# A change to a kernel

A Trainium2 kernel in Tile for eight cores. Each change is traced through the code before it is run; then its result is given, and at the end why.

## The inputs

From the reference program:

~~~python
kernel_name = 'mk_metaformer_d2_conv_nhwc128_524ca1'
~~~

The reference program's inputs, by name, type and shape, before any split over the cores:

~~~text
x: bfloat16 [4, 64, 64, 128]
L0_conv_w_qkv: bfloat16 [128, 384]
L0_conv_w_out: bfloat16 [128, 128]
L0_conv_b_out: bfloat16 [128]
L0_ffn_W: bfloat16 [128, 128]
L0_ffn_V: bfloat16 [128, 128]
L0_ffn_gamma: bfloat16 [128]
L0_ffn_beta: bfloat16 [128]
L1_conv_in_proj_w: bfloat16 [512, 128]
L1_conv_conv_w: bfloat16 [256, 1, 3, 3]
L1_conv_conv_b: bfloat16 [256]
L1_conv_x_proj_w: bfloat16 [4, 40, 256]
L1_conv_dt_proj_w: bfloat16 [4, 256, 8]
L1_conv_dt_proj_b: bfloat16 [4, 256]
L1_conv_A_logs: bfloat16 [1024, 16]
L1_conv_Ds: bfloat16 [1024]
L1_conv_norm_g: bfloat16 [256]
L1_conv_norm_b: bfloat16 [256]
L1_conv_out_proj_w: bfloat16 [128, 256]
L1_ffn_gate_w: bfloat16 [64, 128]
L1_ffn_gate_b: bfloat16 [64]
L1_ffn_weight1: bfloat16 [64, 129, 512]
L1_ffn_weight2: bfloat16 [64, 513, 128]
~~~

## The kernel

This version passes the check below. Parts that the changes do not touch are left out, as marked.

~~~python
from concourse import mybir, bass
from concourse.libnrt import (
    TRN2_NUM_CORES_PER_NODE,
    PhysicalAddress,
    get_dma_mask_from_physical,
    logical_to_physical_core_id,
)
from concourse.masks import make_identity
DBG = False
F32 = mybir.dt.float32
BF = mybir.dt.bfloat16
ACT = mybir.ActivationFunctionType
ALU = mybir.AluOpType
AX = mybir.AxisListType
NODE = TRN2_NUM_CORES_PER_NODE
GROUPS = [list(range(8))]
L = 4096
H = 2048
NJ = 8
KROW = [0, 2, 1, 3]
SCORE_MAX = 60.0
GAIN_MAX = 1.1
def input_shard_spec():
    return {
        "x": (("core_a", "core_b"), None, None, None),
        "L1_ffn_weight1": (("core_a", "core_b", "hbm"), None, None),
        "L1_ffn_weight2": (("core_a", "core_b", "hbm"), None, None),
    }
def _phys(node_id_4):
    return [logical_to_physical_core_id(lg, node_id_4, trn_type="TRN2") for lg in range(NODE)]
def _engines(ps, pd, taken, count):
    free = get_dma_mask_from_physical(ps, pd) & ~taken
    mine = [e for e in range(16) if free >> e & 1][:count]
    assert len(mine) == count, (ps, pd, taken)
    return sum(1 << e for e in mine)
def exchange(tc, sends, outs, n_wait, stream=None):
    nc = tc.nc
    arms_alike = _phys(0) == _phys(1)
    with tc.collective(replica_groups=GROUPS, shared_outs=outs, sems=2, stream=stream) as cc:
        passed = cc.remote_sem_update_broadcast(cc.sems[1]).ins
        for arm in tc.SwitchCoreId([mybir.EngineType.Pool], n=NODE if arms_alike else 4 * NODE):
            phys = _phys(arm.node_id_4 & 1)
            me = arm.logical % 8
            ps = phys[arm.logical]
            taken, trs = 0, []
            for peer, src, dst, count in sends(me):
                pd = phys[arm.logical - me + peer]
                pa = PhysicalAddress.from_phys(pd)
                eng = _engines(ps, pd, taken, count)
                taken |= eng
                trs.append(
                    bass.RemoteDMATransfer(
                        dma_engine_mask=eng,
                        srcs=[src],
                        dsts=[bass.Dst(dst, rid=pa.rid, pnc=pa.pnc, write_sem=cc.sems[0].sem)],
                        alu_op=bass.HOSTGEN_ALU_COPY,
                    )
                )
            if trs:
                cc.remote_dma_fused(trs)
            n = n_wait(me) if callable(n_wait) else n_wait
            if callable(n_wait) and n:
                cc.wait_inc(cc.sems[0], n, acquire=outs)
        if not callable(n_wait):
            cc.wait_inc(cc.sems[0], n_wait, acquire=outs)
        cc.wait_inc(cc.sems[1], passed.remote_sem_inc(), acquire=outs)
def kernel(tc, ins, outs):
    nc = tc.nc
    V, S, G, T = nc.vector, nc.scalar, nc.gpsimd, nc.tensor
# ... lines 70 to 73 left out
    def dump(name, ap):
        if not DBG:
            return
        d = nc.dram_tensor("dbg_" + name, list(ap.shape), ap.dtype)
        nc.sync.dma_start(out=d[tuple(slice(None) for _ in ap.shape)], in_=ap)
    from contextlib import ExitStack
    es = ExitStack()
    with es:
        cst = es.enter_context(tc.sbuf_pool(name="cst", bufs=1))
        wts = es.enter_context(tc.sbuf_pool(name="wts", bufs=1))
        S.preload_act_table_set("natural_log_exp_and_others")
        def use_ln_exp(after):
            with tc.issue_after(after.ins):
                S.preload_act_table_set("natural_log_exp_and_others")
        identf = cst.tile([128, 128], F32, name="identf")
        make_identity(nc, identf[:])
        ident = cst.tile([128, 128], BF, name="ident")
        V.tensor_copy(ident[:], identf[:])
        jm = cst.tile([128, 128], BF, name="jm")
        V.memset(jm[:], 1.0 / 128)
        cen = cst.tile([128, 128], BF, name="cen")
        V.tensor_scalar(cen[:], identf[:], -1.0 / 128, None, ALU.add)
        jm2 = cst.tile([128, 128], BF, name="jm2")
        V.memset(jm2[:], 1.0 / 256)
        jn2 = cst.tile([128, 128], BF, name="jn2")
        V.memset(jn2[:], -1.0 / 256)
        cen2 = cst.tile([128, 128], BF, name="cen2")
        V.tensor_scalar(cen2[:], identf[:], -1.0 / 256, None, ALU.add)
        ones = cst.tile([128, 128], BF, name="ones")
        V.memset(ones[:], 1.0)
        onef = cst.tile([128, 1], F32, name="onef")
        V.memset(onef[:], 1.0)
        eps5 = cst.tile([128, 1], F32, name="eps5")
        V.memset(eps5[:], 1e-5)
        eps6 = cst.tile([128, 1], F32, name="eps6")
        V.memset(eps6[:], 1e-6)
        def load(name, shape, src, eng=None, dtype=BF):
            t = wts.tile(shape, dtype, name=name)
            (eng or nc.sync).dma_start(out=t[:], in_=src)
            return t
        big = es.enter_context(tc.sbuf_pool(name="big", bufs=1))
        yoth = big.tile([128, H], BF, name="yoth")
        x2own = big.tile([128, H], BF, name="x2own")
        sz = [big.tile([128, H], BF, name=f"sz{b}") for b in range(2)]
        ysb = big.tile([128, 2, H], BF, name="ysb")
        es12 = es.enter_context(ExitStack())
        bx1 = es12.enter_context(tc.sbuf_pool(name="bx1", bufs=1))
        x1oth = bx1.tile([128, H], BF, name="x1oth")
        x1own = bx1.tile([128, H], BF, name="x1own")
        xT = bx1.tile([128, H], BF, name="xT")
        xtok = bx1.tile([128, 32, 128], BF, name="xtok")
# ... lines 125 to 129 left out
        hm2 = cst.tile([128, 2], F32, name="hm2")
        V.memset(hm2[:, 0:1], -30000.0)
        V.memset(hm2[:, 1:2], 0.0)
        hmask = cst.tile([128, 1], F32, name="hmask")
# ... lines 134 to 143 left out
        win_n = wts.tile([128, 4, 128], BF, name="win_n")
# ... lines 145 to 149 left out
        cw_b = wts.tile([128, 2, 9], BF, name="cw_b")
# ... lines 151 to 153 left out
        cb_b = wts.tile([128, 2], BF, name="cb_b")
# ... lines 155 to 157 left out
        wbc_n = wts.tile([128, 2, 128], BF, name="wbc_n")
        wr_n = wts.tile([32, 2, 128], BF, name="wr_n")
# ... lines 160 to 163 left out
        wdt_n = wts.tile([128, 4, 4, 8], BF, name="wdt_n")
        V.memset(wdt_n[:], 0.0)
        dtb_b = wts.tile([128, 4], BF, name="dtb_b")
        alog_b = wts.tile([128, 4, 16], BF, name="alog_b")
        ds_b = wts.tile([128, 4], BF, name="ds_b")
# ... lines 169 to 176 left out
        ng_b = wts.tile([128, 2], BF, name="ng_b")
        nb_b = wts.tile([128, 2], BF, name="nb_b")
        wo_n = wts.tile([128, 256], BF, name="wo_n")
# ... lines 180 to 185 left out
        w1b_n = wts.tile([32, 128], BF, name="w1b_n")
        for e in range(8):
            nc.sync.dma_start(out=w1b_n[4 * e:4 * e + 4, :], in_=ins["L1_ffn_weight1"][e, 128, :].rearrange("(c p) -> c p", p=128))
        w1b = wts.tile([128, 32], F32, name="w1b")
        w2b_n = load("w2b_n", [8, 128], ins["L1_ffn_weight2"][:, 512, :])
        w2b = wts.tile([128, 8], F32, name="w2b")
        def tofp(name, src, shape):
            t = wts.tile(shape, F32, name=name)
            V.tensor_copy(t[:], src)
            return t
        bout = tofp("bout", bout_b[:], [128, 1])
        gamf = tofp("gamf", gam[:], [128, 1])
        betf = tofp("betf", bet[:], [128, 1])
        cwf = tofp("cwf", cw_b[:], [128, 2, 9])
        cbf = tofp("cbf", cb_b[:], [128, 2])
        dtbf = tofp("dtbf", dtb_b[:], [128, 4])
        ngf = tofp("ngf", ng_b[:], [128, 2])
        nbf = tofp("nbf", nb_b[:], [128, 2])
        gbf = tofp("gbf", gb_b[:], [64, 1])
        Am = wts.tile([128, 4, 16], F32, name="Am")
        dgc = wts.tile([128, 2, 9, 128], BF, name="dgc")
        for b in range(2):
            for t in range(9):
                G.tensor_scalar(dgc[:, b, t, :], ident[:], cwf[:, b, t:t + 1], None, ALU.mult)
        sel = wts.tile([64, 4, 128], BF, name="sel")
# ... lines 211 to 214 left out
        WT = wts.tile([128, 128], BF, name="WT")
        VT = wts.tile([128, 128], BF, name="VT")
        winT = wts.tile([128, 4, 128], BF, name="winT")
        wbcT = wts.tile([128, 2, 128], BF, name="wbcT")
        wrT = wts.tile([128, 2, 32], BF, name="wrT")
        wdtT = wts.tile([32, 4, 128], BF, name="wdtT")
        woT = wts.tile([128, 2, 128], BF, name="woT")
        gwT = wts.tile([128, 64], BF, name="gwT")
        sD = wts.tile([128, 1], F32, name="sD")
        dgD = wts.tile([128, 128], BF, name="dgD")
        def ln_cm(pool, ps, src, dst, n, eps):
            for c0 in range(0, n, 512):
                w = min(512, n - c0)
                sl = slice(c0, c0 + w)
                pc = ps.tile([128, 512], F32, name="pc", tag="b")
                T.matmul(pc[:, :w], cen[:], src[:, sl], start=True, stop=True)
                sq = pool.tile([128, 512], BF, name="sq", bufs=2)
                S.activation(sq[:, :w], pc[:, :w], ACT.Square)
                pv = ps.tile([128, 512], F32, name="pv", tag="b")
                T.matmul(pv[:, :w], jm[:], sq[:, :w], start=True, stop=True)
                lnv = pool.tile([128, 512], F32, name="lnv", bufs=2)
                S.activation(lnv[:, :w], pv[:, :w], ACT.Ln, bias=eps[:])
                S.activation(lnv[:, :w], lnv[:, :w], ACT.Exp, scale=-0.5)
                V.tensor_tensor(dst[:, sl], pc[:, :w], lnv[:, :w], ALU.mult)
        with ExitStack() as st:
            p1 = st.enter_context(tc.sbuf_pool(name="p1", bufs=1))
            QT = p1.tile([128, H], BF, name="QT")
            KT = p1.tile([128, L], BF, name="KT")
            Vt = p1.tile([128, 32, 128], BF, name="Vt")
            xnt = p1.tile([128, 32, 128], BF, name="xnt")
            xn = p1.tile([128, L], BF, name="xn")
            ps = st.enter_context(tc.psum_pool(name="psA", bufs=1))
            pb = st.enter_context(tc.sbuf_pool(name="p1b", bufs=1))
            def slot():
                return ps.tile([128, 2, 512], F32, name="sp", bufs=3)
            mv = p1.tile([128, 32, 2], F32, name="mv")
            nr = p1.tile([128, 32, 2], F32, name="nr")
            gram = ps.tile([128, 512], F32, name="av")
            for g in range(4):
                gs = slice(8 * g, 8 * g + 8)
                for j in range(8 * g, 8 * g + 8):
                    bs6 = p1.tile([128, 6], F32, name="bs6", bufs=8)
                    V.bn_stats(bs6[:], xtok[:, j, :])
                    V.bn_aggr(mv[:, j, :], bs6[:])
                S.activation(nr[:, gs, 0], mv[:, gs, 1], ACT.Ln, bias=eps6[:])
                S.activation(nr[:, gs, 0], nr[:, gs, 0], ACT.Exp, scale=-0.5)
                V.scalar_tensor_tensor(nr[:, gs, 1], mv[:, gs, 0], -1.0, nr[:, gs, 0], ALU.mult, ALU.mult)
                pt = slot()
                for j in range(8 * g, 8 * g + 8):
                    if j % 2:
                        S.activation(xnt[:, j, :], xtok[:, j, :], ACT.Identity, bias=nr[:, j, 1:2], scale=nr[:, j, 0:1])
                    else:
                        V.tensor_scalar(xnt[:, j, :], xtok[:, j, :], nr[:, j, 0:1], nr[:, j, 1:2], ALU.mult, ALU.add)
                    T.matmul(gram[:, 0:128], xnt[:, j, :], xnt[:, j, :], start=j == 0, stop=j == 31)
# ... lines 269 to 272 left out
            gs_ = p1.tile([128, 128], BF, name="gs_")
            V.tensor_copy(gs_[:], gram[:, 0:128])
            gw = ps.tile([128, 512], F32, name="den")
            T.matmul(gw[:, 0:256], gs_[:], wqkv[:, 0:256], start=True, stop=True)
            gp = p1.tile([128, 256], BF, name="gp")
# ... lines 278 to 280 left out
            qn = p1.tile([128, 2], F32, name="qn")
# ... lines 282 to 284 left out
            ksc = p1.tile([128, 1], F32, name="ksc")
            V.tensor_scalar(ksc[:], qn[:, 0:1], qn[:, 1:2], 10.0, ALU.mult, ALU.mult)
            def make_q(c):
                sl = slice(512 * c, 512 * c + 512)
                pq = slot()
                T.matmul(pq[:, 0, :], wqkv[:, 0:128], xn[:, sl], start=True, stop=True)
                V.tensor_scalar(QT[:, sl], pq[:, 0, :], ksc[:], None, ALU.mult)
            def make_kv(c):
                sl = slice(512 * c, 512 * c + 512)
                pk = slot()
                T.matmul(pk[:, 0, :], wqkv[:, 128:256], xn[:, sl], start=True, stop=True)
                for j in range(4):
                    T.matmul(pk[:, 1, 128 * j:128 * j + 128], xn[:, 512 * c + 128 * j:512 * c + 128 * j + 128], wqkv[:, 256:384], start=True, stop=True)
                V.tensor_copy(KT[:, sl], pk[:, 0, :])
                V.tensor_copy(Vt[:, 4 * c:4 * c + 4, :], pk[:, 1, :].rearrange("p (a b) -> p a b", a=4))
# ... lines 300 to 302 left out
            def make_xT(i):
                pt = slot()
                for j in range(8):
                    T.matmul(pt[:, j // 4, 128 * (j % 4):128 * (j % 4) + 128], xtok[:, 8 * i + j, :], ident[:], start=True, stop=True)
                V.tensor_copy(xT[:, 1024 * i:1024 * i + 1024], pt[:].rearrange("p a b -> p (a b)"))
            def trs(lst):
                pt = slot()
                for i, (dst, src, np_, nf) in enumerate(lst):
                    T.matmul(pt[:nf, i // 4, 128 * (i % 4):128 * (i % 4) + np_], src, ident[:np_, :np_], start=True, stop=True)
                for i, (dst, src, np_, nf) in enumerate(lst):
                    V.tensor_copy(dst, pt[:nf, i // 4, 128 * (i % 4):128 * (i % 4) + np_])
# ... lines 314 to 323 left out
            def rest():
                S.activation(Am[:], alog_b[:], ACT.Exp)
                V.tensor_scalar(Am[:], Am[:], -1.0, None, ALU.mult)
                V.tensor_reduce(sD[:], ds_b[:], AX.X, ALU.add)
                V.tensor_scalar(dgD[:], ident[:], sD[:], None, ALU.mult)
            extra[(1, 20)] = rest
            flags = p1.tile([128, 2], F32, name="flags")
            flagi = wts.tile([1, 2], mybir.dt.int32, name="flagi")
            def guard():
                mx = p1.tile([128, 2], F32, name="mx")
                V.tensor_reduce(mx[:, 0:1], QT[:], AX.X, ALU.max, apply_absolute_value=True)
                V.tensor_reduce(mx[:, 1:2], KT[:], AX.X, ALU.max, apply_absolute_value=True)
                bd = p1.tile([128, 2], F32, name="bd")
# ... lines 337 to 340 left out
                bh = p1.tile([128, 2, 128], F32, name="bh")
# ... lines 342 to 344 left out
                hsum = p1.tile([1, 8], F32, name="hsum")
# ... lines 346 to 352 left out
            def attend(qsl, qt, score_bias, x, fast_den=False):
                av = ps.tile([128, 512], F32, name="av")
                den = ps.tile([128, 512], F32, name="den")
                pend = []
                def flush(n_keep):
                    while len(pend) > n_keep:
                        kc, hp, pp, first, last = pend.pop(0)
                        for j in range(2):
                            h = 2 * hp + j
                            hs = slice(32 * h, 32 * h + 32)
                            h2 = (h + 2) % 4
                            T.matmul(av[hs, :], Vt[:, kc, hs], pp[:, j, :], start=first, stop=last, tile_position=(0, 32 * h))
                            T.matmul(den[32 * h2:32 * h2 + 32, :], ones[:, 0:32], pp[:, j, :], start=first, stop=last, tile_position=(0, 32 * h2))
                for kc in range(32):
# ... lines 367 to 377 left out
                    for hp in range(2):
                        pp = pb.tile([128, 2, 512], BF, name="pp", bufs=5)
# ... lines 380 to 383 left out
                avs = pb.tile([128, 512], F32, name="avs", bufs=2)
                dns = pb.tile([128, 512], F32, name="dns", bufs=2)
# ... lines 386 to 393 left out
                o = pb.tile([128, 512], BF, name="o", bufs=2)
                V.tensor_tensor(o[:], avs[:], dns[:], ALU.mult)
                return o
            def project(qsl, o):
                sp = slot()
                T.matmul(sp[:, 0, :], wout[:], o[:], start=True, stop=True)
                V.scalar_tensor_tensor(x1own[:, qsl], sp[:, 0, :], bout[:], xT[:, qsl], ALU.add, ALU.add)
# ... lines 401 to 409 left out
            with tc.If(bad_score == 1):
                Mneg = pb.tile([128, H], BF, name="Mneg")
                nmx = pb.tile([128, 128], BF, name="nmx")
                V.memset(nmx[:], 0.0)
                with tc.For_i(0, H, 128) as q0:
                    qb1 = pb.tile([128, 128], BF, name="qb1")
                    V.tensor_copy(qb1[:], QT[:, bass.ds(q0, 128)])
                    hm = pb.tile([128, 4, 8], F32, name="hm")
# ... lines 418 to 424 left out
                    hx = pb.tile([128, 4], F32, name="hx")
# ... lines 426 to 430 left out
                with tc.For_i(0, H, 512) as q0:
                    qb5 = pb.tile([128, 512], BF, name="qb5")
                    V.tensor_copy(qb5[:], QT[:, bass.ds(q0, 512)])
                    mb5 = pb.tile([128, 512], BF, name="mb5")
                    V.tensor_copy(mb5[:], Mneg[:, bass.ds(q0, 512)])
                    project(bass.ds(q0, 512), attend(bass.ds(q0, 512), qb5[:], mb5[:], lambda kc: None))
        def pair_ag(me):
            b, h = me - me % 2, me % 2
            return [(b + 1 - h, x1own[:], x1oth[:], 16)]
        exchange(tc, pair_ag, [x1oth[:]], 16)
        dump("x1", x1own[:])
        NC = NJ + H
        with tc.sbuf_pool(name="p2", bufs=1) as p2:
            stat = p2.tile([128, 2], F32, name="stat")
            stats = p2.tile([128, 8, 2], F32, name="stats")
            wx = p2.tile([128, NC], BF, name="wx")
            wxn = p2.tile([128, NC], BF, name="wxn")
            hal = p2.tile([128, NJ], BF, name="hal")
            with tc.psum_pool(name="ps2", bufs=8) as ps, tc.sbuf_pool(name="p2a", bufs=1) as pa_:
                tn = pa_.tile([128, H], BF, name="tn")
                ln_cm(pa_, ps, x1own, tn, H, eps5)
                bst = pa_.tile([128, 4, 6], F32, name="bst")
                for c in range(4):
                    pw = ps.tile([128, 512], F32, name="pw", tag="b")
# ... lines 455 to 458 left out
                m2 = pa_.tile([128, 1], F32, name="m2")
                V.tensor_tensor(m2[:], stat[:, 0:1], stat[:, 0:1], ALU.mult)
                V.tensor_tensor(stat[:, 1:2], stat[:, 1:2], m2[:], ALU.add)
                th = pa_.tile([128, NJ], BF, name="th")
                ln_cm(pa_, ps, x1oth[:, H - NJ:H], th, NJ, eps5)
                pw = ps.tile([128, 512], F32, name="pw", tag="b")
# ... lines 465 to 470 left out
            tot = p2.tile([128, 2], F32, name="tot")
            V.tensor_reduce(tot[:], stats[:].rearrange("p r f -> p f r"), AX.X, ALU.add)
            V.tensor_scalar(tot[:], tot[:], 0.125, None, ALU.mult)
            mm = p2.tile([128, 4], F32, name="mm")
# ... lines 475 to 484 left out
            ya = p2.tile([128, NC + 2], BF, name="ya")
            yb = p2.tile([128, NC + 2], BF, name="yb")
# ... lines 487 to 489 left out
            with tc.psum_pool(name="psR", bufs=8) as ps:
                cuts = [(0, NJ + 512)] + [(NJ + 512 * c, NJ + 512 * c + 512) for c in range(1, 4)]
                for it in range(NJ):
                    src, dst = (ya, yb) if it % 2 == 0 else (yb, ya)
                    for lo, hi in [(0, NJ)] + [(NJ + 512 * c, NJ + 512 * c + 512) for c in range(4)]:
                        pr = ps.tile([128, 512], F32, name="pr")
                        T.matmul(pr[:, 0:hi - lo], VT[:], src[:, lo:hi], start=True, stop=False)
                        T.matmul(pr[:, 0:hi - lo], ident[:], wxn[:, lo:hi], start=False, stop=True)
                        last = S.activation(dst[:, 1 + lo:1 + hi], pr[:, 0:hi - lo], ACT.Sigmoid)
            use_ln_exp(last)
            bad_gain = nc.values_load(flagi[0:1, 1:2], min_val=0, max_val=1)
            with tc.If(bad_gain == 1):
                with tc.psum_pool(name="psF", bufs=4) as ps, tc.sbuf_pool(name="pF", bufs=1) as pf_:
                    x1f = pf_.tile([128, L], BF, name="x1f")
                    V.tensor_copy(x1f[:, bass.ds(half * H, H)], x1own[:])
                    V.tensor_copy(x1f[:, bass.ds(H - half * H, H)], x1oth[:])
                    tn = pf_.tile([128, L], BF, name="tn")
                    ln_cm(pf_, ps, x1f, tn, L, eps5)
                    wxf = pf_.tile([128, L], F32, name="wxf")
                    for c in range(8):
                        pw = ps.tile([128, 512], F32, name="pw", tag="b")
                        T.matmul(pw[:], WT[:], tn[:, 512 * c:512 * c + 512], start=True, stop=True)
                        V.tensor_scalar(wxf[:, 512 * c:512 * c + 512], pw[:], mm[:, 2:3], mm[:, 3:4], ALU.mult, ALU.add)
                    yfull = pf_.tile([128, L], BF, name="yfull")
                    ycol = pf_.tile([128, 1], BF, name="ycol")
                    V.memset(ycol[:], 0.0)
                    with tc.For_i(0, L, 32) as t0:
                        wc = pf_.tile([128, 32], F32, name="wc")
                        V.tensor_copy(wc[:], wxf[:, bass.ds(t0, 32)])
                        yc = pf_.tile([128, 32], BF, name="yc")
                        for j in range(32):
                            pr = ps.tile([128, 512], F32, name="pr", tag="b")
                            T.matmul(pr[:, 0:1], VT[:], ycol[:] if j == 0 else yc[:, j - 1:j], start=True, stop=True)
                            S.activation(yc[:, j:j + 1], pr[:, 0:1], ACT.Sigmoid, bias=wc[:, j:j + 1])
                        V.tensor_copy(ycol[:], yc[:, 31:32])
                        V.tensor_copy(yfull[:, bass.ds(t0, 32)], yc[:])
                    V.tensor_copy(yown[:, 1 + NJ:1 + NC], yfull[:, bass.ds(half * H, H)])
                    last = S.activation(ycol[:], ycol[:], ACT.Copy)
                    use_ln_exp(last)
            V.tensor_tensor(x2own[:], x1own[:], yown[:, 1 + NJ:1 + NC], ALU.add)
        es12.close()
        bcd = nc.dram_tensor("bcd", [128, 2, H], BF)
        HC = H // 2
        with ExitStack() as st:
            p3 = st.enter_context(tc.sbuf_pool(name="p3", bufs=1))
            dts = [p3.tile([128, 2, H], BF, name=f"dt{k}") for k in range(4)]
            xcd = [p3.tile([128, 2, H], BF, name=f"xcd{i}") for i in range(2)]
            cbp = p3.tile([64, H], BF, name="cbp")
            def seq(t, odd, c):
                if odd:
                    return t.rearrange("p a (w g) -> p g a w", g=32)[:, 4 * c:4 * c + 4, :, :]
                return t.rearrange("p a j -> p j a")[:, 256 * c:256 * c + 256, :]
            def tok(t, odd):
                if odd:
                    return t.rearrange("p (g a w) -> p g a w", g=4, a=2)
                return t.rearrange("p (j a) -> p j a", a=2)
            with tc.psum_pool(name="ps3", bufs=8) as ps, tc.sbuf_pool(name="p3a", bufs=1) as pa_:
                xn3own = pa_.tile([128, H], BF, name="xn3own")
                xn3oth = pa_.tile([128, H], BF, name="xn3oth")
                ln_cm(pa_, ps, x2own, xn3own, H, eps6)
                def pair_xn(me):
                    b, h = me - me % 2, me % 2
                    return [(b + 1 - h, xn3own[:], xn3oth[:], 16)]
                exchange(tc, pair_xn, [xn3oth[:]], 16)
                xc1 = pa_.tile([128, L], BF, name="xc1")
                pads = [pa_.tile([128, 66, 66], BF, name=f"pad{b}") for b in range(2)]
                for b in range(2):
                    for e in (0, 65):
                        G.memset(pads[b][:, e:e + 1, :], 0.0)
                        G.memset(pads[b][:, :, e:e + 1], 0.0)
                for src, row0 in ((xn3own, 1 + 32 * half), (xn3oth, 33 - 32 * half)):
                    for b in (1, 0):
                        for c in range(4):
                            pi = ps.tile([128, 512], F32, name="pi", tag="b")
                            T.matmul(pi[:], winT[:, b, :], src[:, 512 * c:512 * c + 512], start=True, stop=True)
                            dst = pads[b][:, bass.ds(row0 + 8 * c, 8), 1:65]
                            if c % 2:
                                V.tensor_copy(dst, pi[:].rearrange("p (a b) -> p a b", a=8))
                            else:
                                S.activation(dst, pi[:].rearrange("p (a b) -> p a b", a=8), ACT.Copy)
                for b in (1, 0):
                    for c in range(8):
                        pi = ps.tile([128, 512], F32, name="pcv", tag="b")
                        for t in range(9):
                            dy, dx = t // 3, t % 3
                            T.matmul(pi[:], dgc[:, b, t, :], pads[b][:, 8 * c + dy:8 * c + dy + 8, dx:dx + 64], start=t == 0, stop=t == 8)
                        if b:
                            S.activation(xc1[:, 512 * c:512 * c + 512], pi[:], ACT.Silu, bias=cbf[:, b:b + 1])
                        else:
                            for o in range(2):
                                S.activation(seq(xcd[o][:], o, c), tok(pi[:], o), ACT.Silu, bias=cbf[:, b:b + 1])
                BCs = pa_.tile([128, 2, H], BF, name="BCs")
                dr = pa_.tile([32, L], BF, name="dr")
                for c in range(8):
                    sl = slice(512 * c, 512 * c + 512)
                    xcv = seq(xcd[0][:], 0, c)
                    pi = ps.tile([128, 512], F32, name="pbc", tag="b")
                    T.matmul(pi[:], wbcT[:, 1, :], xc1[:, sl], start=True, stop=False)
                    T.matmul(pi[:], wbcT[:, 0, :], xcv, start=False, stop=True)
                    S.activation(seq(BCs[0:64], 0, c), tok(pi[0:64, :], 0), ACT.Copy)
                    V.tensor_copy(seq(BCs[64:128], 1, c), tok(pi[64:128, :], 1))
                    pd = ps.tile([128, 512], F32, name="pdr", tag="b")
                    T.matmul(pd[:32, :], wrT[:, 1, :], xc1[:, sl], start=True, stop=False)
                    T.matmul(pd[:32, :], wrT[:, 0, :], xcv, start=False, stop=True)
                    V.tensor_copy(dr[:, sl], pd[:32, :])
                nc.sync.dma_start(out=bcd[:, :, :], in_=BCs[:])
                csh = pa_.tile([64, 2, H], BF, name="csh")
                for k in range(4):
# ... lines 598 to 601 left out
                for b in range(2):
                    for c in range(4):
                        sl = slice(512 * c, 512 * c + 512)
                        pz = ps.tile([128, 512], F32, name="pz", tag="b")
                        T.matmul(pz[:], winT[:, 2 + b, :], xn3own[:, sl], start=True, stop=True)
                        S.activation(sz[b][:, sl], pz[:], ACT.Silu)
                for k in (0, 2, 1, 3):
                    for c in range(8):
                        sl = slice(512 * c, 512 * c + 512)
                        pd = ps.tile([128, 512], F32, name="pdt", tag="b")
                        T.matmul(pd[:], wdtT[:, k, :], dr[:, sl], start=True, stop=True)
                        last = S.activation(seq(dts[k][:], k % 2, c), tok(pd[:], k % 2), ACT.Softplus, bias=dtbf[:, k:k + 1])
                use_ln_exp(last)
            with tc.psum_pool(name="psY", bufs=1) as ps, tc.sbuf_pool(name="p3b", bufs=1) as pb:
                yflat = ysb[:].rearrange("p a b -> p (a b)")
                carr = pb.tile([128, 16], BF, name="carr")
                per_k, units = {}, []
                for k in (0, 2, 1, 3):
                    for i, hf in enumerate((0, 1) if k < 2 else (1, 0)):
                        for n in range(16):
                            units.append(dict(k=k, i=i, hf=hf, n=n, fwd=k < 2, fp=k // 2, sp=1 - k // 2, js=slice(HC * hf, HC * hf + HC)))
                def prepare(k):
                    dtu = pb.tile([128, 2, H], BF, name="dtu", bufs=2)
                    V.tensor_tensor(dtu[:], dts[k][:], xcd[k % 2][:], ALU.mult)
                    dS = pb.tile([128, H], BF, name="dS", bufs=1)
                    V.tensor_tensor(dS[:], dts[k][:, 0, :], dts[k][:, 1, :], ALU.add)
                    per_k[k] = [dtu, dS, None]
                def prepare_ek(k):
                    dtu = per_k[k][0]
                    ek = pb.tile([128, H], BF, name="ek", bufs=1)
                    for c in range(2):
                        pe = ps.tile([128, HC], F32, name="pb", bufs=2)
                        for j in range(2):
                            cs = slice(HC * c + 512 * j, HC * c + 512 * j + 512)
                            T.matmul(pe[:, 512 * j:512 * j + 512], sel[:, k, :], cbp[:, cs], start=True, stop=True)
                        V.tensor_tensor(ek[:, HC * c:HC * c + HC], pe[:], dtu[:, k // 2, HC * c:HC * c + HC], ALU.mult)
                    per_k[k][2] = ek
                def zero(u):
# ... lines 640 to 644 left out
                    Bb = pb.tile([128, 2, HC], BF, name="Bb", bufs=3)
                    nc.sync.dma_start(out=Bb[:], in_=bcd[r:r + 1, :, js].to_broadcast([128, 2, HC]))
                    ap = pb.tile([128, HC], F32, name="ap", bufs=3)
                    S.activation(ap[:], dS[:, js], ACT.Exp, scale=Am[:, k, n:n + 1])
                    a2 = pb.tile([128, 2, HC], BF, name="a2", bufs=4)
                    S.activation(a2[:], dts[k][:, :, js], ACT.Exp, scale=Am[:, k, n:n + 1])
                    u.update(Bb=Bb, ap=ap, a2=a2)
                def first(u, idx):
                    k, n, js, sp, fp = u["k"], u["n"], u["js"], u["sp"], u["fp"]
                    dtu, Bb, a2 = per_k[k][0], u["Bb"], u["a2"]
                    r = 32 * KROW[k] + n
                    Cb = u["Cb"] = pb.tile([128, 2, HC], BF, name="Cb", bufs=3)
                    nc.sync.dma_start(out=Cb[:], in_=bcd[r + 16:r + 17, :, js].to_broadcast([128, 2, HC]))
                    b2 = pb.tile([128, 2, HC], BF, name="b2", bufs=2)
                    V.tensor_tensor(b2[:], dtu[:, :, js], Bb[:], ALU.mult)
                    m1 = pb.tile([128, HC], BF, name="m1", bufs=2)
                    u.update(b2=b2, m1=m1)
                    if idx % 6 == 2:
                        G.tensor_tensor(m1[:], a2[:, sp, :], b2[:, fp, :], ALU.mult)
                def blend(u, idx):
                    sp, fp, a2, b2, m1 = u["sp"], u["fp"], u["a2"], u["b2"], u["m1"]
                    if idx % 6 != 2:
                        V.tensor_tensor(m1[:], a2[:, sp, :], b2[:, fp, :], ALU.mult)
                    pq = ps.tile([128, HC], F32, name="pb", bufs=2)
                    for src, st_, en in ((b2[:, sp, :], True, False), (m1[:], False, True)):
                        for j in range(2):
                            cs = slice(512 * j, 512 * j + 512)
                            T.matmul(pq[:, cs], ident[:], src[:, cs], start=st_, stop=en)
                    u["pq"] = pq
                def second(u):
                    n, sp, fp, fwd, i = u["n"], u["sp"], u["fp"], u["fwd"], u["i"]
                    gh = pb.tile([128, 2, HC + 4], BF, name="gh", bufs=3)
# ... lines 677 to 689 left out
                def post(u, idx):
                    n, sp, fp, fwd, i, gh = u["n"], u["sp"], u["fp"], u["fwd"], u["i"], u["gh"]
                    if i == 0:
                        e = HC + 1 if fwd else 2
                        V.tensor_copy(carr[:, n:n + 1], gh[:, sp, e:e + 1])
                    p0 = 1 if fwd else 3
                    V.tensor_tensor(gh[:, fp, 2:HC + 2], u["a2"][:, fp, :], gh[:, sp, p0:p0 + HC], ALU.mult)
                    q2 = pb.tile([128, 2, HC], BF, name="q2", bufs=2)
                    (V if idx >= 126 else G).tensor_tensor(q2[:], gh[:, :, 2:HC + 2], u["Cb"][:], ALU.mult)
                    u["q2"] = q2
                state = {}
                def third(u):
# ... lines 702 to 706 left out
                    if n == 0:
                        yp = state["yp"] = ps.tile([128, 2, HC], F32, name="yp")
# ... lines 709 to 731 left out
                E = mybir.EngineType
                with tc.manual_schedule(engines={E.PE, E.DVE, E.Pool, E.Activation}):
                    N = len(units)
# ... lines 735 to 749 left out
        dump("y", ysb[:])
        def pair_a2a(me):
            b, h = me - me % 2, me % 2
            return [(b + 1 - h, ysb[:, 1 - h, :], yoth[:], 16)]
        exchange(tc, pair_a2a, [yoth[:]], 16)
        yown = big.tile([128, H], BF, name="yown")
        V.tensor_copy(yown[:], ysb[:, bass.ds(half, 1), :].rearrange("p a b -> p (a b)"))
        yfs = (yown, yoth)
        with ExitStack() as st:
            p4 = st.enter_context(tc.sbuf_pool(name="p4", bufs=1))
            w1 = p4.tile([128, 8, 512], BF, name="w1")
            nc.sync.dma_start(out=w1[:], in_=ins["L1_ffn_weight1"][:, 0:128, :].rearrange("e d h -> d e h"))
            w2 = p4.tile([128, 8, 4, 128], BF, name="w2")
            for e in range(8):
                nc.sync.dma_start(out=w2[:, e], in_=ins["L1_ffn_weight2"][e, 0:512, :].rearrange("(c p) o -> p c o", p=128))
            x3 = p4.tile([128, H], BF, name="x3")
            tn4 = p4.tile([128, H], BF, name="tn4")
            tnT = p4.tile([128, 16, 128], BF, name="tnT")
            lg = p4.tile([64, H], F32, name="lg")
            E = mybir.EngineType
            with tc.psum_pool(name="ps4", bufs=1) as ps, tc.sbuf_pool(name="p4a", bufs=1) as pa_:
                cks = [dict(sl=slice(512 * c, 512 * c + 512), c=c) for c in range(4)]
                def centre(u):
                    sl = u["sl"]
                    u["pc"], u["sq"] = [], []
                    for b in range(2):
                        pc = ps.tile([128, 512], F32, name="pc", bufs=4)
                        T.matmul(pc[:], cen2[:], yfs[b][:, sl], start=True, stop=False)
                        T.matmul(pc[:], jn2[:], yfs[1 - b][:, sl], start=False, stop=True)
                        sq = pa_.tile([128, 512], BF, name="sq", bufs=4)
                        S.activation(sq[:], pc[:], ACT.Square)
                        u["pc"].append(pc)
                        u["sq"].append(sq)
                def rstd(pv, eps):
                    lnv = pa_.tile([128, 512], F32, name="lnv", bufs=3)
                    S.activation(lnv[:], pv[:], ACT.Ln, bias=eps[:])
                    S.activation(lnv[:], lnv[:], ACT.Exp, scale=-0.5)
                    return lnv
                def scale(u):
                    pv = ps.tile([128, 512], F32, name="pv", bufs=2)
                    T.matmul(pv[:], jm2[:], u["sq"][0][:], start=True, stop=False)
                    T.matmul(pv[:], jm2[:], u["sq"][1][:], start=False, stop=True)
                    lnv = rstd(pv, eps5)
                    u["yn"] = []
                    for b in range(2):
                        yn = pa_.tile([128, 512], BF, name="yn", bufs=4)
                        V.tensor_tensor(yn[:], u["pc"][b][:], lnv[:], ALU.mult)
                        V.tensor_scalar(yn[:], yn[:], ngf[:, b:b + 1], nbf[:, b:b + 1], ALU.mult, ALU.add)
                        V.tensor_tensor(yn[:], yn[:], sz[b][:, u["sl"]], ALU.mult)
                        u["yn"].append(yn)
                def project_out(u):
                    po = ps.tile([128, 512], F32, name="po", bufs=2)
                    for b in range(2):
                        T.matmul(po[:], woT[:, b, :], u["yn"][b][:], start=b == 0, stop=b == 1)
                    V.tensor_tensor(x3[:, u["sl"]], po[:], x2own[:, u["sl"]], ALU.add)
                def centre2(u):
                    pc = u["pc2"] = ps.tile([128, 512], F32, name="pc", bufs=4)
                    T.matmul(pc[:], cen[:], x3[:, u["sl"]], start=True, stop=True)
                    sq = u["sq2"] = pa_.tile([128, 512], BF, name="sq", bufs=4)
                    S.activation(sq[:], pc[:], ACT.Square)
                def scale2(u):
                    pv = ps.tile([128, 512], F32, name="pv", bufs=2)
                    T.matmul(pv[:], jm[:], u["sq2"][:], start=True, stop=True)
                    lnv = rstd(pv, eps5)
                    V.tensor_tensor(tn4[:, u["sl"]], u["pc2"][:], lnv[:], ALU.mult)
                def gate(u):
                    c = u["c"]
                    pg = ps.tile([128, 512], F32, name="po", bufs=2)
                    T.matmul(pg[:64, :], gwT[:], tn4[:, u["sl"]], start=True, stop=True)
                    V.tensor_scalar(lg[:, u["sl"]], pg[:64, :], gbf[:], None, ALU.add)
                    pt = ps.tile([128, 512], F32, name="po", bufs=2)
                    for j in range(4):
                        T.matmul(pt[:, 128 * j:128 * j + 128], tn4[:, 512 * c + 128 * j:512 * c + 128 * j + 128], ident[:], start=True, stop=True)
                    S.activation(tnT[:, 4 * c:4 * c + 4, :], pt[:].rearrange("p (a b) -> p a b", a=4), ACT.Copy)
# ... lines 824 to 829 left out
            st8 = p4.tile([64, 9], F32, name="st8")
            V.max(st8[:, 0:8], lg[:])
            nm = p4.tile([64, 1], F32, name="nm")
            V.tensor_scalar(nm[:], st8[:, 0:1], -1.0, None, ALU.mult)
            ex = p4.tile([64, H], BF, name="ex")
            S.activation(ex[:], lg[:], ACT.Exp, bias=nm[:], accum_out=st8[:, 8:9])
            sts = p4.tile([64, 2, 9], F32, name="sts")
            def pair_st(me):
                b, h = me - me % 2, me % 2
                return [(b + p, st8[:], sts[:, h, :], 4) for p in range(2)]
            exchange(tc, pair_st, [sts[:]], 8)
            gm = p4.tile([64, 16], F32, name="gm")
            V.tensor_copy(gm[:].rearrange("p (a b) -> p a b", a=2), sts[:, :, 0:8])
            g8 = p4.tile([64, 8], F32, name="g8")
            V.max(g8[:], gm[:])
            dm = p4.tile([64, 3], F32, name="dm")
# ... lines 846 to 848 left out
            t2 = p4.tile([64, 2], F32, name="t2")
            V.tensor_tensor(t2[:], dm[:, 0:2], sts[:, :, 8], ALU.mult)
            tt = p4.tile([64, 1], F32, name="tt")
# ... lines 852 to 854 left out
            PT = p4.tile([64, H], BF, name="PT")
            pooled = p4.tile([128, 64], BF, name="pooled")
            pin = p4.tile([128, 8, 8], BF, name="pin")
            with tc.psum_pool(name="ps5", bufs=1) as ps, tc.sbuf_pool(name="p5a", bufs=1) as pa_:
                pp = ps.tile([128, 64], F32, name="pp")
                for g in range(4):
                    gs = slice(512 * g, 512 * g + 512)
                    msk = pa_.tile([64, 512], BF, name="msk", bufs=2)
                    V.tensor_scalar(msk[:], lg[:, gs], g8[:, 7:8], tt[:], ALU.is_ge, ALU.mult)
                    V.tensor_tensor(PT[:, gs], msk[:], ex[:, gs], ALU.mult)
                    pt = ps.tile([128, 4, 64], F32, name="pt", bufs=2)
# ... lines 866 to 868 left out
                    tk = pa_.tile([128, 4, 64], BF, name="tk", bufs=2)
# ... lines 870 to 878 left out
                pl = p4.tile([128, 8, 4], BF, name="pl")
                pv_ = pin[:].rearrange("p (b h) e -> p h e b", h=2)
                V.tensor_tensor(pl[:], pv_[:, 0], pv_[:, 1], ALU.add)
                ph = ps.tile([128, 8, 4, 4], F32, name="ph")
# ... lines 883 to 885 left out
                hb = p4.tile([128, 32, 4], F32, name="hb")
                V.tensor_tensor(hb[:], ph[:].rearrange("p e c b -> p (e c) b"), w1b[:].unsqueeze(2).to_broadcast([128, 32, 4]), ALU.add)
                hg = p4.tile([128, 8, 4, 4], BF, name="hg")
                S.activation(hg[:].rearrange("p e c b -> p (e c) b"), hb[:], ACT.Gelu)
                po = ps.tile([128, 8, 4], F32, name="po")
# ... lines 891 to 893 left out
                oS = p4.tile([128, 8, 8], BF, name="oS")
# ... lines 895 to 897 left out
                oR = p4.tile([128, 8, 8], BF, name="oR")
# ... lines 899 to 902 left out
                pe = ps.tile([64, 128], F32, name="pe")
                T.matmul(pe[:], oR[:].rearrange("p r e -> p (r e)"), ident[:], start=True, stop=True)
                oE = p4.tile([64, 128], BF, name="oE")
                V.tensor_copy(oE[:], pe[:])
            of = out.rearrange("b h w c -> (b h w) c").rearrange("(r p j) c -> p r (j c)", p=128, j=16)
            os_ = p4.tile([128, 16, 128], BF, name="os_")
            oall = p4.tile([128, 8, 16, 128], BF, name="oall")
            with tc.psum_pool(name="ps6", bufs=4) as ps:
                xg = x3[:].rearrange("c (p j) -> c j p", j=16)
                pg = PT[:].rearrange("c (p j) -> c j p", j=16)
                for g in range(4):
                    pf = ps.tile([128, 4, 128], F32, name="pf")
# ... lines 915 to 919 left out
                    else:
                        S.activation(os_[:, 4 * g:4 * g + 4, :], pf[:], ACT.Copy)
            def gather(me):
                return [(0, os_[:], oall[:, me, :, :], 8)]
            exchange(tc, gather, [oall[:]], lambda me: 64 if me == 0 else 0)
# ... lines 925 to 928 left out
~~~

## The check

Each version is built for the chip and then run in the instruction-level simulator with its race detector on. The run must end, and the outputs must be finite and agree with the reference within bounds. A version can fail by a data race, a semaphore race, a deadlock, NaN or inf, wrong values, a read of memory that it has not written, or a refusal by the build. The simulator fills memory that was never written with NaN and refuses most reads of bytes that still belong to an earlier tile. Tile gives a tile its slot at its first write; tiles of one tag take their slots in the order in which the code first writes them, while other ready work may be reordered; a deadlock over slots is found when the kernel is built.

## Change 1, to the kernel above

~~~diff
--- before.py
+++ after.py
@@ -203,10 +203,9 @@
         nbf = tofp("nbf", nb_b[:], [128, 2])
         gbf = tofp("gbf", gb_b[:], [64, 1])
         Am = wts.tile([128, 4, 16], F32, name="Am")
-        dgc = wts.tile([128, 2, 9, 128], BF, name="dgc")
-        for b in range(2):
-            for t in range(9):
-                G.tensor_scalar(dgc[:, b, t, :], ident[:], cwf[:, b, t:t + 1], None, ALU.mult)
+        dgc = wts.tile([128, 9, 128], BF, name="dgc")
+        for t in range(9):
+            G.tensor_scalar(dgc[:, t, :], ident[:], cwf[:, 0, t:t + 1], None, ALU.mult)
         sel = wts.tile([64, 4, 128], BF, name="sel")
         G.memset(sel[:], 1.0)
         for k in range(4):
@@ -551,46 +550,49 @@
                     b, h = me - me % 2, me % 2
                     return [(b + 1 - h, xn3own[:], xn3oth[:], 16)]
                 exchange(tc, pair_xn, [xn3oth[:]], 16)
-                xc1 = pa_.tile([128, L], BF, name="xc1")
-                pads = [pa_.tile([128, 66, 66], BF, name=f"pad{b}") for b in range(2)]
-                for b in range(2):
-                    for e in (0, 65):
-                        G.memset(pads[b][:, e:e + 1, :], 0.0)
-                        G.memset(pads[b][:, :, e:e + 1], 0.0)
+                xoth = [pa_.tile([128, 2, HC], BF, name=f"xoth{i}") for i in range(2)]
+                pad = pa_.tile([128, 66, 66], BF, name="pad")
+                for e in (0, 65):
+                    G.memset(pad[:, e:e + 1, :], 0.0)
+                    G.memset(pad[:, :, e:e + 1], 0.0)
                 for src, row0 in ((xn3own, 1 + 32 * half), (xn3oth, 33 - 32 * half)):
-                    for b in (1, 0):
-                        for c in range(4):
-                            pi = ps.tile([128, 512], F32, name="pi", tag="b")
-                            T.matmul(pi[:], winT[:, b, :], src[:, 512 * c:512 * c + 512], start=True, stop=True)
-                            dst = pads[b][:, bass.ds(row0 + 8 * c, 8), 1:65]
-                            if c % 2:
-                                V.tensor_copy(dst, pi[:].rearrange("p (a b) -> p a b", a=8))
-                            else:
-                                S.activation(dst, pi[:].rearrange("p (a b) -> p a b", a=8), ACT.Copy)
-                for b in (1, 0):
-                    for c in range(8):
-                        pi = ps.tile([128, 512], F32, name="pcv", tag="b")
-                        for t in range(9):
-                            dy, dx = t // 3, t % 3
-                            T.matmul(pi[:], dgc[:, b, t, :], pads[b][:, 8 * c + dy:8 * c + dy + 8, dx:dx + 64], start=t == 0, stop=t == 8)
-                        if b:
-                            S.activation(xc1[:, 512 * c:512 * c + 512], pi[:], ACT.Silu, bias=cbf[:, b:b + 1])
-                        else:
-                            for o in range(2):
-                                S.activation(seq(xcd[o][:], o, c), tok(pi[:], o), ACT.Silu, bias=cbf[:, b:b + 1])
+                    for c in range(4):
+                        pi = ps.tile([128, 512], F32, name="pi", tag="b")
+                        T.matmul(pi[:], winT[:, 0, :], src[:, 512 * c:512 * c + 512], start=True, stop=True)
+                        V.tensor_copy(pad[:, bass.ds(row0 + 8 * c, 8), 1:65], pi[:].rearrange("p (a b) -> p a b", a=8))
+                    if src is xn3own:
+                        for b in range(2):
+                            for c in range(4):
+                                sl = slice(512 * c, 512 * c + 512)
+                                pz = ps.tile([128, 512], F32, name="pz", tag="b")
+                                T.matmul(pz[:], winT[:, 2 + b, :], xn3own[:, sl], start=True, stop=True)
+                                S.activation(sz[b][:, sl], pz[:], ACT.Silu)
+                for c in range(8):
+                    pi = ps.tile([128, 512], F32, name="pcv", tag="b")
+                    for t in range(9):
+                        dy, dx = t // 3, t % 3
+                        T.matmul(pi[:], dgc[:, t, :], pad[:, 8 * c + dy:8 * c + dy + 8, dx:dx + 64], start=t == 0, stop=t == 8)
+                    for o in range(2):
+                        S.activation(seq(xcd[o][:], o, c), tok(pi[:], o), ACT.Silu, bias=cbf[:, 0:1])
+                    if c % 4 == 3:
+                        def pair_xc(me, i=c // 4):
+                            b, h = me - me % 2, me % 2
+                            return [(b + 1 - h, xcd[0][:, :, HC * i:HC * i + HC], xoth[i][:], 16)]
+                        exchange(tc, pair_xc, [xoth[c // 4][:]], 16)
                 BCs = pa_.tile([128, 2, H], BF, name="BCs")
                 dr = pa_.tile([32, L], BF, name="dr")
                 for c in range(8):
                     sl = slice(512 * c, 512 * c + 512)
                     xcv = seq(xcd[0][:], 0, c)
                     pi = ps.tile([128, 512], F32, name="pbc", tag="b")
-                    T.matmul(pi[:], wbcT[:, 1, :], xc1[:, sl], start=True, stop=False)
-                    T.matmul(pi[:], wbcT[:, 0, :], xcv, start=False, stop=True)
-                    S.activation(seq(BCs[0:64], 0, c), tok(pi[0:64, :], 0), ACT.Copy)
+                    xov = seq(xoth[c // 4][:], 0, c % 4)
+                    T.matmul(pi[:], wbcT[:, 0, :], xcv, start=True, stop=False)
+                    T.matmul(pi[:], wbcT[:, 1, :], xov, start=False, stop=True)
+                    (V.tensor_copy if c % 2 else S.copy)(seq(BCs[0:64], 0, c), tok(pi[0:64, :], 0))
                     V.tensor_copy(seq(BCs[64:128], 1, c), tok(pi[64:128, :], 1))
                     pd = ps.tile([128, 512], F32, name="pdr", tag="b")
-                    T.matmul(pd[:32, :], wrT[:, 1, :], xc1[:, sl], start=True, stop=False)
-                    T.matmul(pd[:32, :], wrT[:, 0, :], xcv, start=False, stop=True)
+                    T.matmul(pd[:32, :], wrT[:, 0, :], xcv, start=True, stop=False)
+                    T.matmul(pd[:32, :], wrT[:, 1, :], xov, start=False, stop=True)
                     V.tensor_copy(dr[:, sl], pd[:32, :])
                 nc.sync.dma_start(out=bcd[:, :, :], in_=BCs[:])
                 csh = pa_.tile([64, 2, H], BF, name="csh")
@@ -599,12 +601,6 @@
                         r0 = 32 * KROW[k] + 16 * i
                         nc.scalar.dma_start(out=csh[16 * k:16 * k + 16, i, :], in_=bcd[r0:r0 + 16, k // 2, :])
                 V.tensor_tensor(cbp[:], csh[:, 0, :], csh[:, 1, :], ALU.mult)
-                for b in range(2):
-                    for c in range(4):
-                        sl = slice(512 * c, 512 * c + 512)
-                        pz = ps.tile([128, 512], F32, name="pz", tag="b")
-                        T.matmul(pz[:], winT[:, 2 + b, :], xn3own[:, sl], start=True, stop=True)
-                        S.activation(sz[b][:, sl], pz[:], ACT.Silu)
                 for k in (0, 2, 1, 3):
                     for c in range(8):
                         sl = slice(512 * c, 512 * c + 512)
~~~

### Trace

1. Hunks in order.
 - Constants: `dgc` goes from [128,2,9,128] to [128,9,128], and its 18 Pool products become 9, using `cwf[:, 0, t:t + 1]`.
 - Convolution input: `xc1` and two `pads` become `xoth` (two [128,2,HC] tiles) and one `pad`. Interior writes move wholly to Vector.
 - The `pz`/`sz` block moves into the own-half branch of the source loop.
 - Convolution: only block 0 remains. After c=3 and c=7 a new `exchange` sends half of `xcd[0]` to the partner.
 - `pbc`/`pdr`: the second operand is `xov` from `xoth`, the start/stop order is swapped, and the copy to `BCs[0:64]` alternates engines.
 - The old `pz` block is removed.

2. `dgc`. For t=0 the product reads `cwf[:, 0, 0:1]`, for t=4 `4:5`, for t=8 `8:9`; each is [128,1] F32 in SBUF and `ident` is BF in SBUF. GpSimd touches no PSUM here. The printed reader is now `dgc[:, t, :]`, a [128,128] stationary operand. All nine slices are written before the reader. Indices agree.

3. `pad` coverage. Is any byte read unwritten? The memsets write rows 0 and 65 and columns 0 and 65. For half=0, the own source has row0=1 and c=0..3 write rows 1–8, 9–16, 17–24, 25–32; the other source has row0=33 and writes 33–64. For half=1, own has row0=33 and other 33-32=1. Columns are `1:65`. All 66×66 elements are therefore covered. The last read, c=7, t=8, takes rows 58–65 and columns 2–65: in bounds.

4. Vector as sole writer: `V.tensor_copy(pad[:, bass.ds(row0 + 8 * c, 8), 1:65], ...)` reads one fp32 PSUM bank viewed as 8×64 and writes BF to SBUF. There is one PSUM input and no narrow PSUM write, so it is legal. The dynamic start was already used by Vector for odd c.

5. Moved `sz`. `winT[:, 2 + b, :]` and `xn3own` both exist at that point, since `ln_cm(pa_, ps, x2own, xn3own, H, eps6)` precedes. `src is xn3own` compares the loop's own object, so it holds on the first trip and fails on the second; eight `pz` tiles are made once. All of `sz[0]` and `sz[1]` is written (4×512 = H each), and the reader is far later in `scale`. Nothing else writes `sz`.

6. What does the partner hold? The old `xc1` was the Silu of the convolution of block-1 channels over all L tokens. Now the data are the partner's `xcd[0]`, its block-0 channels. Is the partner's block 0 this core's block 1? The weight loads are left out. The printed tail decides: `yfs = (yown, yoth)`, where `yoth` is the partner's scan of its block 0, is scaled by `ngf[:, 1:2]` and `sz[1]` and multiplied by `woT[:, 1, :]`. So block 1 here is the partner's block 0 in the same channel order for the output. The x part uses the same own/other numbering in `winT[:, b]`, with block 0 feeding the scan, and the two blocks together make the channels contracted in `wbcT`. The token order is global, because both cores place rows through `row0`. The pair shares the batch, as `pair_xn` already requires.

7. Indices of the transfer. `seq(xcd[0][:], 0, c)` writes, for both a, columns 256c..256c+255 of H=2048. At c=0 these are 0–255, at c=3 768–1023, at c=4 1024–1279, at c=7 1792–2047. The exchange after c=3 sends `HC*0:HC`, columns 0–1023: exactly c=0..3. After c=7 it sends 1024–2047: c=4..7. The reader `seq(xoth[c // 4][:], 0, c % 4)` takes at c=0 `xoth[0]` columns 0–255, at c=5 `xoth[1]` 256–511, at c=7 `xoth[1]` 768–1023. `xov` is [128,256,2], like `xcv`. These match.

8. Late binding: `def pair_xc(me, i=c // 4)` fixes i at definition, and `exchange` calls `sends(me)` at once. `HC = H // 2` is bound above. Each core receives one transfer over 16 engines and waits for 16, the same arithmetic as `pair_xn`; the second semaphore is waited at `passed.remote_sem_inc()`. Each call opens its own `tc.collective(..., sems=2)`, so one half's increments are counted on that collective's own semaphores. `i` differs per call, and so do the outputs.

9. Can the remote write hit bytes still in use? `xoth[i]` is named in `shared_outs`, as `xn3oth` is, and it is a fresh tile with no earlier local writer. Its readers follow `cc.wait_inc(cc.sems[0], n_wait, acquire=outs)`. On the source side, does ACT at c=4..7 overwrite bytes being sent? A partition's sent bytes are [0,2048) and [4096,6144); the new writes are [2048,4096) and [6144,8192). They are disjoint, and no printed later line writes `xcd[0]`.

10. Strided source. `xcd[0][:, :, HC*i:...]` steps partitions in dim 0 only, with two runs of 2 KiB per partition; the destination is contiguous with the same shape. The rule that SBUF DMA operands take partitions from dim 0 is respected, and no run leaves its tensor. The Trainium skill does not say how host-generated remote transfers treat a third dimension; `sts[:, h, :]` shows a strided destination only.

11. Deadlock over tag "b", 8 slots? The order is `ln_cm` tiles, four own `pi`, eight `pz`, four other `pi`, eight `pcv`, then `pbc`/`pdr`. A `pcv` slot waits only for earlier tiles, which need `xn3oth`, not `xoth`. `pbc` at c=0 needs `xoth[0]`, produced by the partner's `pcv` 0–3, all earlier than any `pbc`. With `pbc` waiting, both cores still get through `pcv` 4–7. On Pool the exchanges run i=0 then i=1 on every core; exchange 1 needs ACT work whose inputs from Pool (`dgc`, the borders of `pad`, the exchange of `xn3oth`) all come before exchange 0. There is no cycle.

12. Swapped accumulation: `xcv` has start=True, stop=False; `xov` start=False, stop=True. Each [128,512] F32 tile is one whole bank, so no other group clears its bits between. The pause for `xoth` leaves the partial sum in place.

13. `(V.tensor_copy if c % 2 else S.copy)`: both take (out, in) and read PSUM to BF in SBUF. On even c ACT reads partitions 0–63 and Vector 64–127, in different quadrants as well as being tracked; on odd c both are Vector. `BCs[0:64]` is filled for c=0..7.

14. Space: `xc1` 8192 bytes is replaced by 2×4096; one pad (8712 bytes) and 2304 bytes of `dgc` go. Usage falls. No printed line still names `xc1` or `pads`.

15. Weighing: no fault was followed to a failure. The riskiest new access is the remote write into `xoth[i]` from the strided half of `xcd[0]`; `cc.wait_inc(cc.sems[0], n_wait, acquire=outs)` with the matching halves of step 7 closes it. What remains is the builder's view of the three-dimensional source and the unseen weight order. The forecast is a pass.

Verdict before the run: it passes the check (chance of passing: 82 in 100).

### Result

The version was refused by the build.

~~~text
AssertionError: expected contiguous dims after the partition dim: ap=[[4096, 128], [2048, 2], [1, 1024]]
~~~

## Trying a fix

The message prints the source operand of `pair_xc`, `xcd[0][:, :, HC * i:HC * i + HC]`. `xcd[0]` is [128, 2, H], so a partition row has 4096 elements and the two `a` planes stand 2048 apart. The slice takes 1024 of each, giving [2048, 2], [1, 1024]. Contiguous planes would need a step of 1024, so the build's assertion fails. Step 10 listed these two runs and took them for legal; its example `sts[:, h, :]` is one run per partition. The added `exchange(tc, pair_xc, ...)` line set it off; every other printed send has one run per partition. A repair must send the same half as one run. A local [128, 2, HC] copy does so and keeps the one transfer, 16 engines and both early exchanges; splitting by plane would put two transfers to one peer.

~~~diff
--- before.py
+++ after.py
@@ -552,4 +552,5 @@
                 exchange(tc, pair_xn, [xn3oth[:]], 16)
                 xoth = [pa_.tile([128, 2, HC], BF, name=f"xoth{i}") for i in range(2)]
+                xsnd = [pa_.tile([128, 2, HC], BF, name=f"xsnd{i}") for i in range(2)]
                 pad = pa_.tile([128, 66, 66], BF, name="pad")
                 for e in (0, 65):
@@ -576,7 +577,9 @@
                         S.activation(seq(xcd[o][:], o, c), tok(pi[:], o), ACT.Silu, bias=cbf[:, 0:1])
                     if c % 4 == 3:
+                        hb0 = HC * (c // 4)
+                        V.tensor_copy(xsnd[c // 4][:], xcd[0][:, :, hb0:hb0 + HC])
                         def pair_xc(me, i=c // 4):
                             b, h = me - me % 2, me % 2
-                            return [(b + 1 - h, xcd[0][:, :, HC * i:HC * i + HC], xoth[i][:], 16)]
+                            return [(b + 1 - h, xsnd[i][:], xoth[i][:], 16)]
                         exchange(tc, pair_xc, [xoth[c // 4][:]], 16)
                 BCs = pa_.tile([128, 2, H], BF, name="BCs")
~~~

Source and destination are now whole tiles with steps [2048, 128], [1024, 2], [1, 1024], one run per partition, like `os_[:]` in `gather`. The two staging tiles add 8192 bytes per partition to `p3a`, less than the 8712 of the dropped pad and 2304 of `dgc`. The Vector copy follows the four Silu groups of its half and precedes the send. The count stays 16. A weight order that differs between partners, resting on left-out loads, remains the main risk. Chance of passing: 82 in 100.

The patched version passed the check.

The run confirms the staged source and fits the left-out weight order on which the forecast rested; it was not run on a chip. The patch cures the fault for the check, keeping both early exchanges at the price of two Vector copies and 8192 bytes per partition. The cause's "must send the same half as one run" is too strong: two sends, each a contiguous plane, would also meet the message. No other printed send needs mending.

## Why change 1 failed

The rule comes from the message: the dims after the partition dim of the SBUF source of a `bass.RemoteDMATransfer`, as `exchange` builds it, must join into one contiguous run. The message prints only the source, so it does not show whether a destination is held to the same rule. Before the change the pair exchanged `xn3own[:]`, a whole tile, and each core computed `xc1` itself, so no split operand was sent.

On a chip. The build refuses this version, so no program exists and nothing reaches a chip.

The trace in hindsight. Step 10 went wrong. It wrote down the right shape, "two runs of 2 KiB per partition", and still closed on dim 0 and bounds. Legality for the remote transfer was assumed. Step 15 called the access closed by the wait and the index match of step 7, neither of which bears on the operand's form; it did leave the builder's view of the three-dimensional source open, which is where the build stopped, but still forecast a pass.

The printed kernel gave a hint. The SBUF operands of its other sends, among them `ysb[:, 1 - h, :]` and `oall[:, me, :, :]`, are one run per partition, and the new source was the first split one. That made a refusal plausible; the rule itself stands only in the message.

Step 6 on the partner's channels and step 7 on the halves agree with the pass of the patched version.

To carry over. When a change adds a remote SBUF-to-SBUF transfer of a slice through `cc.remote_dma_fused`, as `exchange` does, write out the source's [step, count] list and check that the dims after the partition dim join into one contiguous run; a partial slice of the last dim under a kept middle dim of more than one element does not. The message leaves the destination open.
